# A change to a kernel

A Trainium2 kernel in raw Bass. Each change is traced through the code before it is run; then its result is given, and at the end why.

## The inputs

From the reference program:

~~~python
kernel_name = 'mk_seq_postln_d2_jaxref_r8_ea76f7'
~~~

The reference program's inputs, by name, type and shape:

~~~text
L0_attn_inputs: float32 [4, 512, 128]
L0_attn_ln_gamma: float32 [128]
L0_attn_ln_beta: float32 [128]
L0_attn_Wq: float32 [16, 16]
L0_attn_bq: float32 [16]
L0_attn_Wk: float32 [16, 16]
L0_attn_bk: float32 [16]
L0_attn_Wv: float32 [16, 16]
L0_attn_bv: float32 [16]
L0_attn_Wp: float32 [16, 16]
L0_attn_u_bias: float32 [8, 16]
L0_attn_v_bias: float32 [8, 16]
L0_attn_Wo: float32 [128, 128]
L0_attn_bo: float32 [128]
L0_ffn_rms_w: float32 [128]
L0_ffn_gate_w: float32 [8, 128]
L0_ffn_W1: float32 [8, 128, 512]
L0_ffn_b1: float32 [8, 512]
L0_ffn_W2: float32 [8, 512, 128]
L0_ffn_b2: float32 [8, 128]
L1_attn_W_in: float32 [128, 512]
L1_attn_b_in: float32 [512]
L1_attn_conv_w: float32 [256, 1, 3]
L1_attn_conv_b: float32 [256]
L1_attn_Wa: float32 [256, 256]
L1_attn_ba: float32 [256]
L1_attn_Wb: float32 [256, 256]
L1_attn_bb: float32 [256]
L1_attn_Wc: float32 [256, 256]
L1_attn_bc: float32 [256]
L1_attn_Wo: float32 [256, 128]
L1_attn_bo: float32 [128]
L1_attn_gamma: float32 [128]
L1_attn_beta: float32 [128]
L1_ffn_router_w: float32 [128, 14]
L1_ffn_w1: float32 [14, 128, 256]
L1_ffn_b1: float32 [14, 256]
L1_ffn_w2: float32 [14, 256, 128]
L1_ffn_b2: float32 [14, 128]
~~~

## The kernel

This version passes the check below. Parts that the changes do not touch are left out, as marked.

~~~python
from contextlib import ExitStack
import numpy as np
import concourse.bass as bass
from concourse import mybir
from concourse.alu_op_type import AluOpType as ALU
F32 = mybir.dt.float32
I32 = mybir.dt.int32
U32 = mybir.dt.uint32
ACT = mybir.ActivationFunctionType
AX = mybir.AxisListType
P = 128
B, S, D = 4, 512, 128
TB = S // P
NTOK = B * TB
H, DH = 8, 16
HG = 4
# ... lines 17 to 20 left out
INNER = 256
NC = INNER // P
RING = 3
HP = 32
# ... lines 25 to 53 left out
COL_B, WIDE_B = columns(FIELDS_E)
COL_R, WIDE_R = columns(FIELDS_R)
def plan_attention():
    jobs, plan = [], []
# ... lines 58 to 95 left out
    for b in range(B):
# ... lines 97 to 105 left out
        at(base + 31, ("job", "logits", b))
        at(base + 32, ("job", "rank", b))
        at(base + 33, ("scatter", b))
    plan += [("score", 0), ("exp", 0, 0), ("exp", 0, 1), ("score", 1)]
    for s in range(STEPS + 2 * per + 2):
        if s < STEPS:
            plan.append(("turn", s, 0))
        if TB <= s < STEPS + TB:
            plan.append(("values", s // TB - 1, s % TB))
            if (s // TB - 1) % 2 == 1 and s % TB == TB - 1:
                plan.append(("ctx", (s // TB - 1) // 2))
        if s < STEPS:
            plan.append(("turn", s, 1))
        if s + 1 < STEPS:
            plan += [("exp", s + 1, 0), ("exp", s + 1, 1)]
        for e in later.pop(s, []):
            put(e)
        if s + 2 < STEPS:
            plan.append(("score", s + 2))
    assert not later, later
    return jobs, plan
def plan_after_experts(l, steps_of=lambda b: [("normed", b)]):
    plan = [("sum", 0)]
    for b in range(1, B + 1):
        if b < B:
            plan.append(("sum", b))
# ... lines 132 to 158 stand in the diff
    power = {e: k + 1 for k, e in enumerate(e for e in plan if e[0] in ("stats", "post", "rms"))}
    variance = {e: k + 1 for k, e in enumerate(e for e in plan if e[0] in ("stats", "post"))}
    middle = plan_recurrence()
    final = plan_after_experts(1)
# ... lines 163 to 169 stand in the diff
    out_view = out.rearrange("b (t p) d -> p (b t) d", p=P)
    with ExitStack() as ctx:
        def sb(name, shape, dt=F32):
            return ctx.enter_context(nc.sbuf_tensor(name, shape, dt))
        def sem(name):
            return ctx.enter_context(nc.semaphore(name))
        banks = ctx.enter_context(nc.psum_tensor("banks", [P, 8, 512], F32))
        bank = [banks[:, i, :] for i in range(8)]
        ca = sb("ca", [P, WIDE_A])
        cb = sb("cb", [P, WIDE_B])
        def A(name, rows=slice(None)):
            at, w = COL_A[name]
            return ca[rows, at:at + w]
        def C(name, a=0, n=None, rows=slice(None)):
            at, w = COL_B[name]
            return cb[rows, at + a:at + a + (w - a if n is None else n)]
        QW = S + 1
# ... lines 187 to 195 left out
            return v
        ka, kb, qb, qa = by_batch(S), by_batch(S), by_batch(S), by_batch(QW)
        wp1 = arena1[:, 0:E1 * WW1]
        wbuf = arena1[:, E1 * WW1:E1 * WW1 + RING * WW].rearrange("p (r w) -> p r w", r=RING)
# ... lines 200 to 207 stand in the diff
        att = arena2[:, E0 * WW0:E0 * WW0 + ATT2]
        arena3 = sb("arena3", [P, 2 * 2 * TB * S])
        probT = arena3[:, :].rearrange("p (r j t q) -> p r j t q", r=2, j=HG, t=TB)
        cr2 = arena3[:, 0:WIDE_R]
        def R(name, a=0, n=None, rows=slice(None)):
            at, w = COL_R[name]
            return cr2[rows, at + a:at + a + (w - a if n is None else n)]
        xa = sb("xa", [P, NTOK, D])
        xbw = sb("xb", [P, NTOK, DW])
        xcw = sb("xc", [P, NTOK, DW])
        xb, xc = xbw[:, :, 0:D], xcw[:, :, 0:D]
        z = sb("z", [P, TB, D])
        xnT = sb("xnT", [P, QW])
# ... lines 221 to 229 left out
        t2 = sb("t2", [P, S])
        t3 = sb("t3", [P, S])
        work = sb("work", [P, 4 * S])
        prob = work[:, :].rearrange("p (r k) -> p r k", r=4)
        hT = work[:, 0:RING * F0].rearrange("p (r f) -> p r f", r=RING)
# ... lines 235 to 240 stand in the diff
        wqT = t3[:, 0:P]
        sel = t2[:, 0:HG * DH]
        wo = sb("wo", [P, D])
# ... lines 244 to 253 left out
        xnT2 = sb("xnT2", [P, S])
        zeros = sb("zeros", [P, DW])
        lg = sb("lg", [P, NTOK * E1])
# ... lines 257 to 259 left out
        own_flat, upto_flat, run = (sb(n, [P, E1 * each]) for n in ("own", "upto_tile", "run"))
# ... lines 261 to 269 left out
        xTs = t2[:, 0:RING * P].rearrange("p (r q) -> p r q", r=RING)
        rec_at = [0]
        def rec(*dims):
            n = int(np.prod(dims))
            v = arena2[:, rec_at[0]:rec_at[0] + n]
# ... lines 275 to 288 stand in the diff
        s_ct = sem("s_ct")
        s_cb = sem("s_cb")
        s_w0 = sem("s_w0")
# ... lines 292 to 305 left out
        s_v = sem("s_v")
# ... lines 307 to 325 left out
        s_cr = sem("s_cr")
# ... lines 327 to 330 left out
        s_gath = [[sem(f"s_gath{l}_{b}") for b in range(B)] for l in range(2)]
        s_xload = [[sem(f"s_xload{l}_{r}") for r in range(RING)] for l in range(2)]
        s_ystore = [[sem(f"s_ystore{l}_{r}") for r in range(RING)] for l in range(2)]
        s_xT = [sem(f"s_xT{l}") for l in range(2)]
        s_xTs = [sem(f"s_xTs{l}") for l in range(2)]
        s_wb = [sem(f"s_wb{l}") for l in range(2)]
        s_h = [sem(f"s_h{l}") for l in range(2)]
        s_act = [sem(f"s_act{l}") for l in range(2)]
# ... lines 339 to 346 stand in the diff
        s_conv = sem("s_conv")
        s_rs = sem("s_rs")
        s_uf = sem("s_uf")
        s_u = sem("s_u")
        s_rg = sem("s_rg")
        s_ract = sem("s_ract")
        s_bu = sem("s_bu")
        s_scan = sem("s_scan")
        s_cy = sem("s_cy")
        s_ro = sem("s_ro")
# ... lines 357 to 360 left out
        DA, PT, CTX, JOB = bank[4], bank[5], bank[6], bank[7]
# ... lines 362 to 365 left out
        early = {"pem": PT, "wqT": bank[4], "fold": CTX, "bias": PT, "zT": JOB, "k": bank[2], "t1": bank[3], "t2": bank[0], "corr": bank[1]}
        n_early = 9
        job_bank = [early[j[0]] if k < n_early else JOB for k, j in enumerate(jobs)]
# ... lines 369 to 378 left out
        def _(eng):
# ... lines 380 to 383 left out
            eng.dma_start(cb[:, :], cb_in[:, 0:WIDE_B]).then_inc(s_cb, 16)
# ... lines 385 to 423 left out
        def _(eng):
# ... lines 425 to 441 left out
            def scatter(l, b, rows_from):
# ... lines 443 to 447 left out
            for e in plan:
# ... lines 449 to 491 left out
                elif kind == "delta":
# ... lines 493 to 497 left out
                    eng.tensor_tensor(delta[:, i, :, :], A("ident").unsqueeze(1).broadcast_to([P, HG, P]),
                                      corr[:, b % 2, i, g * HG:(g + 1) * HG].unsqueeze(2).broadcast_to([P, HG, P]),
                                      ALU.mult).then_inc(s_delta, 1)
                elif kind == "post":
# ... lines 502 to 504 left out
                    eng.tensor_scalar(dev[:, 0, :], mv[:, 1, :, 1], 1.0, 1e-5, ALU.mult, ALU.add).then_inc(s_gstep, 1)
# ... lines 506 to 511 left out
                elif kind == "rms":
                    eng.wait_ge(s_pow, power[("post", b)])
                    eng.tensor_tensor(rstd[:, 3, :], dev[:, 0, :], rstd[:, 1, :], ALU.mult).then_inc(s_gstep, 1)
                    steps[0] += 1
                    eng.wait_ge(s_gstep, steps[0])
                    eng.tensor_tensor(rstd[:, 3, :], rstd[:, 3, :], rstd[:, 2, :], ALU.mult).then_inc(s_pow, 1)
                elif kind == "post2" and b < B - 1:
                    eng.wait_ge(s_pow, power[("post", b)])
                    for t in range(TB):
                        eng.tensor_scalar(xb[:, b * TB + t, :], xb[:, b * TB + t, :], mv[:, 1, t, 0:1],
                                          rstd[:, 1, t:t + 1], ALU.subtract, ALU.mult).then_inc(s_x1, 1)
            nvar = len(variance)
            def results(l, nt):
                def tokens(m, r, turn):
                    eng.wait_ge(s_xload[l][r], 16 * (turn + 1))
                    eng.tensor_copy(back[:, m:m + 1], xt[:, r, D:DW].bitcast(I32)).then_inc(s_back[l], 1)
                def store(m, r):
                    eng.wait_ge(s_yb[l], m + 1)
                    eng.wait_ge(s_back[l], m + 1)
                    eng.indirect_dma_start(ys[l][:, :], bass.IndirectOffsetOnAxis(ap=back[:, m:m + 1], axis=0),
                                           yb[:, r, :], None, bounds_check=B * S - 1, oob_is_err=False)\
# ... lines 533 to 542 left out
            def both_deviations(b):
                tiles = slice(b * TB, (b + 1) * TB)
                eng.wait_ge(s_var, nvar + place_of[(0, "sum", b)])
                eng.wait_ge(s_gstep, steps[0])
                eng.tensor_scalar(rstda[:, 0, tiles], mva[:, 0, tiles, 1], 1.0, 1e-5, ALU.mult, ALU.add).then_inc(s_gstep, 1)
                eng.tensor_scalar(rstda[:, 1, tiles], mva[:, 0, tiles, 1], 1.0 + 1e-5, 1e-10, ALU.mult, ALU.add)\
                   .then_inc(s_gstep, 1)
                steps[0] += 2
                eng.wait_ge(s_gstep, steps[0])
# ... lines 552 to 558 stand in the diff
                elif kind == "sum":
                    both_deviations(b)
                elif kind == "out":
                    deviations(0, kind, b, 0)
                elif kind == "u":
                    for c in range(NC):
# ... lines 565 to 581 stand in the diff
                    deviations(1, kind, b, 0)
        @block.scalar
        def _(eng):
            for kind, *w in plan:
                if kind == "exp":
# ... lines 587 to 591 left out
                    eng.activation(prob[:, r, :], bank[r], ACT.Exp, bias=nmax[:, s % 2, jj:jj + 1]).then_inc(s_exp, 1)
                elif kind == "turn":
                    s, jj = w
                    _, _, v, i, j0 = place_of_step(s)
# ... lines 596 to 598 left out
                    eng.activation(probT[:, v % 2, j0 + jj, :, i % 2 * P:(i % 2 + 1) * P], PT.rearrange("p (t q) -> p t q", t=TB),
                                   ACT.Copy).then_inc(s_pTs, 1)
                elif kind == "ctx":
# ... lines 602 to 605 left out
                    eng.activation(cxr, CTX, ACT.Copy).then_inc(s_cx, 1)
                elif kind == "job" and jobs[w[0]][0] in by_act:
# ... lines 608 to 610 left out
                    if name == "wqT":
                        eng.activation(wqT, job_bank[k][:, 0:P], ACT.Copy).then_inc(s_outa, 1)
                    elif name == "fold":
                        eng.activation(wo[:, :], bank[4][:, P:2 * P], ACT.Copy).then_inc(s_wo, 1)
                        eng.activation(wt[:, :], job_bank[k], ACT.Copy).then_inc(s_outa, 1)
                    elif name == "zT":
                        if b:
                            eng.wait_ge(s_job, number[("t2", b - 1, NG - 1)] + 1)
                        eng.activation(xnT[:, 0:S], job_bank[k], ACT.Identity, bias=A("beta"), scale=A("gamma"))\
                           .then_inc(s_outa, 1)
                    else:
                        if b:
                            eng.wait_ge(s_job, number[("out", b - 1)] + 1)
                        eng.activation(cxT, job_bank[k], ACT.Copy).then_inc(s_outa, 1)
            def router_exp(l, E):
                eng.wait_ge(s_pick[l], B)
                eng.activation(lg[:, 0:NTOK * E], lg[:, 0:NTOK * E], ACT.Exp).then_inc(s_rte, 1)
            def experts(l, nt, F, func):
                CH = F // P
                def tile(m, r, first):
# ... lines 631 to 633 left out
                    for c in range(CH):
                        eng.activation(hT[:, r, c * P:(c + 1) * P], bank[r][:, c * P:(c + 1) * P], func,
                                       bias=wbuf[:, r, 2 * F + c:2 * F + c + 1]).then_inc(s_act[l], 1)
                for m in range(2 * RING):
                    tile(m, m % RING, m < RING)
                with eng.Fori(2, nt // RING) as it:
                    for r in range(RING):
# ... lines 641 to 682 stand in the diff
        def _(eng):
            ident = A("ident")
            eng.wait_ge(s_ca, 16)
            def warm(n, into):
                for _ in range(n):
                    eng.matmul(into, ident, ca[:, 0:512], start=True, stop=True)
            def ranks(l, b, into):
                E = (E0, E1)[l]
# ... lines 691 to 693 left out
                mm = eng.matmul(into_te, C("ones"), upto_tile[:, 0:E, 0:TB].rearrange("p e t -> p t e"),
                                start=False, stop=True)
                if b == B - 1:
                    mm = eng.matmul(into[:, TB * E:(TB + 1) * E], C("ones"), upto_tile[:, 0:E, TB], start=True, stop=True)
                return mm
            used = {}
            for kind, *w in plan:
                if kind == "score":
                    s = w[0]
                    b, g, _, i, j0 = place_of_step(s)
# ... lines 704 to 717 left out
                    def diagonal(jj):
                        rows = slice(HP * (j0 + jj), HP * (j0 + jj + 1))
                        return eng.matmul(DA[:, jj * P:(jj + 1) * P], qa[rows, r, g, mine], ka[rows, r, g, mine],
                                          start=True, stop=True)
                    def before(jj):
                        rows = slice(HP * (j0 + jj), HP * (j0 + jj + 1))
# ... lines 724 to 726 left out
                    def behind(jj):
                        rows = slice(HP * (j0 + jj), HP * (j0 + jj + 1))
# ... lines 729 to 737 left out
                elif kind == "turn":
# ... lines 739 to 742 left out
                    for t in range(TB):
                        mm = eng.transpose(PT[:, t * P:(t + 1) * P], prob[:, 2 * (s % 2) + jj, t * P:(t + 1) * P], ident)
                    mm.then_inc(s_pT, 1)
                elif kind == "values":
# ... lines 747 to 754 left out
                    for j in range(HG):
                        h = g * HG + j
                        mm = eng.matmul(CTX[HP * j:HP * (j + 1), 2 * P * hh:2 * P * (hh + 1)],
# ... lines 758 to 760 left out
                elif kind == "job":
# ... lines 762 to 769 left out
                    if name == "pem":
                        mm = eng.matmul(bk[:, 0:H], A("wp"), A("pem"), start=True, stop=True)
                    elif name == "wqT":
# ... lines 773 to 776 left out
                        mm = eng.transpose(bk[:, 0:P], A("wq"), ident)
                    elif name == "fold":
                        eng.wait_ge(*after("wqT", 0))
                        for n, m in enumerate(("m1_0", "m2_0", "m1_1", "m2_1")):
                            mm = eng.matmul(bk[:, n * P:(n + 1) * P], wqT, A(m), start=True, stop=True)
                    elif name == "bias":
# ... lines 783 to 787 left out
                        mm = eng.matmul(bk[:, 4 + H:4 + 2 * H], colB, pm1[:, :], start=True, stop=True)
                    elif name == "zT":
                        eng.wait_ge(s_z, TB * (a[0] + 1))
                        for t in range(TB):
                            mm = eng.transpose(bk[:, t * P:(t + 1) * P], z[:, t, :], ident)
                    elif name == "k":
                        eng.wait_ge(*after("zT", a[0]))
                        mm = eng.matmul(bk, A(f"wk{a[1]}"), xnT[:, 0:S], start=True, stop=True)
                    elif name == "v":
                        eng.wait_ge(*after("zT", a[0]))
                        for t in range(TB):
                            mm = eng.matmul(bk[:, t * D:(t + 1) * D], xnT[:, t * P:(t + 1) * P],
                                            A("wv").rearrange("p (h d) -> p h d", h=H)[:, :, 0:DH],
                                            start=True, stop=True)
                    elif name in ("t1", "t2"):
# ... lines 803 to 806 left out
                        mm = eng.matmul(bk, wt[:, n * P:(n + 1) * P], xnT[:, 0:S], start=True, stop=True)
                    elif name == "corr":
# ... lines 809 to 811 left out
                        for t in range(TB):
                            mm = eng.matmul(bk[:, t * H:(t + 1) * H], xnT[:, t * P + 1:(t + 1) * P + 1],
                                            few[:, 4:4 + H], start=True, stop=True)
                    elif name == "ctxT":
                        eng.wait_ge(s_cx, a[0] + 1)
                        for t in range(TB):
                            mm = eng.transpose(bk[:, t * P:(t + 1) * P], cxr[:, t * P:(t + 1) * P], ident)
                    elif name == "cxT":
                        eng.wait_ge(*after("ctxT", NG * a[0] + NG - 1))
                        for t in range(TB):
                            mm = eng.transpose(bk[:, t * P:(t + 1) * P], cxq[:, t, :], ident)
                    elif name == "out":
                        eng.wait_ge(*after("cxT", a[0]))
                        eng.wait_ge(s_wo, 1)
                        for t in range(TB):
                            mm = eng.matmul(bk[:, t * D:(t + 1) * D], cxT[:, t * P:(t + 1) * P], wo[:, :],
                                            start=True, stop=True)
                    elif name == "xT":
                        eng.wait_ge(s_xn2, TB * (a[0] + 1))
                        for t in range(TB):
                            mm = eng.transpose(bk[:, t * P:(t + 1) * P], xc[:, a[0] * TB + t, :], ident)
                    elif name == "logits":
                        eng.wait_ge(*after("xT", a[0]))
                        eng.wait_ge(s_cb, 16)
                        for t in range(TB):
                            mm = eng.matmul(bk[:, t * E0:(t + 1) * E0], xnT2[:, t * P:(t + 1) * P], C("gate"),
                                            start=True, stop=True)
                    elif name == "rank":
                        mm = ranks(0, a[0], bk)
                    mm.then_inc(s_job, 1)
# ... lines 842 to 844 left out
            def experts(l, nt, F):
                CH = F // P
                def transpose(m, r, it):
# ... lines 848 to 850 left out
                    eng.transpose(bank[6][:, 0:P], xt[:, r, 0:D], ident).then_inc(s_xT[l], 1)
                def hidden(m, r, first):
# ... lines 853 to 856 left out
                    for c in range(CH):
                        mm = eng.matmul(bank[r][:, c * P:(c + 1) * P], wbuf[:, r, c * P:(c + 1) * P], xTs[:, r, :],
                                        start=True, stop=True)
                    mm.then_inc(s_h[l], 1)
                def result(m, r, first):
# ... lines 862 to 864 left out
                    for c in range(CH):
                        mm = eng.matmul(bank[3 + r][:, 0:D], hT[:, r, c * P:(c + 1) * P],
                                        wbuf[:, r, F + c * D:F + (c + 1) * D], start=(c == 0), stop=(c == CH - 1))
                    mm.then_inc(s_y[l], 1)
# ... lines 869 to 877 left out
                        hidden(it * RING + (r - 1), (r - 1) % RING, False)
                        result(it * RING + (r - 2), (r - 2) % RING, False)
                hidden(nt - 1, RING - 1, False)
# ... lines 881 to 924 stand in the diff
                    for t in range(TB):
# ... lines 926 to 938 stand in the diff
        def _(eng):
            last = [None]
            tally = {}
            def count(s):
                tally[s.name] = tally.get(s.name, 0) + 1
                last[0] = (s, tally[s.name])
                return s
            def own():
                eng.wait_ge(*last[0])
# ... lines 948 to 957 left out
            def stats(rows, half_, sem_out):
                own()
                for t in range(TB):
                    eng.bn_stats(st[:, t, :], rows(t)).then_inc(count(s_v), 1)
# ... lines 962 to 969 left out
            def choose(l, b, logits, freed):
                E = (E0, E1)[l]
                N = TB * E
                K = (C, R)[l]
# ... lines 974 to 978 left out
                eng.tensor_reduce(top, by_tile(logits, E), AX.X, ALU.max).then_inc(count(s_v), 1)
# ... lines 980 to 983 left out
                eng.scalar_tensor_tensor(out=pick[:, 0:N], in0=part, scalar=0.0, in1=K(f"rev{l}", 0, N),
                                         op0=ALU.is_ge, op1=ALU.mult).then_inc(count(s_v), 1)
# ... lines 986 to 991 left out
                eng.tensor_tensor_scan(upto_flat[:, 0:E * each], run[:, 0:E * each], own_flat[:, 0:E * each], 0.0,
                                       ALU.mult, ALU.add).then_inc(count(s_pick[l]), 1)
            def put_in_place(l, b, found, freed):
                E = (E0, E1)[l]
# ... lines 996 to 1006 left out
            def tabulate(l, totals, nt, width):
                E = (E0, E1)[l]
# ... lines 1009 to 1014 left out
                held = t3[0:1, 0:nt * E].rearrange("p (m e) -> p m e", e=E)
# ... lines 1016 to 1050 left out
            for kind, *w in plan:
# ... lines 1052 to 1123 left out
                elif kind == "job" and jobs[w[0]][0] not in by_act:
# ... lines 1125 to 1173 left out
                    elif name == "ctxT":
                        b, g = divmod(a[0], NG)
                        rows = bk.rearrange("p (t j d) -> p t j d", t=TB, j=HG)
# ... lines 1177 to 1198 left out
            def experts(l, nt, F, width, wp):
# ... lines 1200 to 1205 left out
                def turned(m, r, first):
# ... lines 1207 to 1209 left out
                    eng.tensor_copy(xTs[:, r, :], bank[6][:, 0:P]).then_inc(s_xTs[l], 1)
                def result(m, r, turn, first):
                    eng.wait_ge(s_y[l], m + 1)
                    if not first:
                        eng.wait_ge(s_ystore[l][r], turn * 16)
                    eng.wait_ge(s_wb[l], m + 1)
                    eng.tensor_tensor(yb[:, r, :], bank[3 + r][:, 0:D], wbuf[:, r, 2 * F + F // P:width], ALU.add)\
# ... lines 1217 to 1231 left out
            def stats_of(rows, k, tiles):
                own()
                for t in tiles:
                    eng.bn_stats(sta[:, t, :], rows[:, t, :]).then_inc(count(s_v), 1)
# ... lines 1236 to 1238 left out
            def normed_of(dst, rows, k, tiles, sem_each, stat=0):
                own()
                for t in tiles:
                    eng.tensor_scalar(dst(t), rows[:, t, :], mva[:, stat, t, 0:1], rstda[:, k, t:t + 1],
                                      ALU.subtract, ALU.mult).then_inc(count(sem_each), 1)
            def returned(l, b, tiles):
                eng.wait_ge(s_gath[l][b], 16)
                own()
                for t in tiles:
                    eng.scalar_tensor_tensor(out=xc[:, t, :], in0=xa[:, t, :], scalar=sm[:, 4, t:t + 1],
                                             in1=xb[:, t, :], op0=ALU.mult, op1=ALU.add).then_inc(count(s_v), 1)
                stats_of(xc, 0, tiles)
            npow = len(power)
# ... lines 1252 to 1262 stand in the diff
                    returned(0, b, tiles)
                elif kind == "normed":
                    eng.wait_ge(s_pow, npow + place_of[(0, "sum", b)])
                    normed_of(lambda t: xb[:, t, :], xc, 0, tiles, s_v)
# ... lines 1267 to 1310 stand in the diff
                    eng.scalar_tensor_tensor(out=xb[:, b * TB:(b + 1) * TB, :], in0=xb[:, b * TB:(b + 1) * TB, :],
                                             scalar=2.0, in1=bank[7][:, :].rearrange("p (t d) -> p t d", t=TB),
                                             op0=ALU.mult, op1=ALU.add).then_inc(count(s_res), 1)
                    stats_of(xb, 0, tiles)
# ... lines 1315 to 1326 stand in the diff
                elif kind == "rank":
                    eng.wait_ge(s_turn, turn[(kind, b)])
                    put_in_place(1, b, bank[6], s_took)
            tabulate(1, bank[6][0:1, TB * E1:(TB + 1) * E1], NT1, WW1)
            gates(1, E1)
            experts(1, NT1, F1, WW1, wp1)
            for kind, b in final:
                tiles = range(b * TB, (b + 1) * TB)
                if kind == "sum":
                    returned(1, b, tiles)
                elif kind == "normed":
                    eng.wait_ge(s_pow, npow + place_of[(1, "sum", b)])
                    normed_of(lambda t: xc[:, t, :], xc, 0, tiles, s_fin)
def kernel(**inputs):
# ... lines 1341 to 1345 left out
    div = np.exp(np.arange(0, D, 2, dtype=f32) * f32(-np.log(10000.0) / D)).astype(np.float64)
# ... lines 1347 to 1419 left out
    def experts(w1, b1, w2, b2):
        E, _, F = w1.shape
# ... lines 1422 to 1434 left out
~~~

## The check

Each version is built for the chip and then run in the instruction-level simulator with its race detector on. The run must end, and the outputs must be finite and agree with the reference within bounds. A version can fail by a data race, a semaphore race, a deadlock, NaN or inf, wrong values, a read of memory that it has not written, or a refusal by the build. The simulator fills memory that was never written with NaN and refuses most reads of bytes that still belong to an earlier tile. The race detector takes semaphore waits and drains, with what follows from them, as order. Queue order serves between TensorE's matmuls and transposes, except in the row-tile case below; on another engine it does not order a compute instruction's write after an earlier compute instruction's read, whatever the distance. It also counts as data races, when nothing orders them, two engines on one PSUM bank and 32-partition quadrant, reads included; two matmuls from different row tiles of one tiling mode into one bank and quadrant; and two Pool instructions in which different Q7 cores both read or both write the same 16 partitions, the cores being counted from each operand's start partition. A wait on an engine's compute instruction covers its earlier compute instructions. Most reads of SBUF or PSUM bytes last written under another tensor's name are refused, padding included.

## Change 1, to the kernel above

~~~diff
--- before.py
+++ after.py
@@ -132,27 +132,17 @@
         plan += steps_of(b - 1)
     return plan
 def plan_recurrence():
-    head = {0: [("z", 0), ("in", 0), ("normed", 0)], 1: [("conv", 0), ("normed", 1)], 2: [("normed", 2)],
-            3: [("normed", 3)]}
-    plan = plan_after_experts(0, lambda b: head[b])
-    for b in range(B + 1):
-        if b + 1 < B:
-            plan += [("z", b + 1), ("in", b + 1)]
-        if b < B:
-            plan += [("u", b)]
-        if b >= 1:
-            plan += [("out", b - 1)]
-        if b < B:
-            plan += [("gate", b)]
-        if b + 1 < B:
-            plan += [("conv", b + 1)]
-        if b >= 1:
-            plan += [("x3", b - 1), ("router", b - 1)]
-        if b < B:
-            plan += [("scan", b)]
-        if b >= 1:
-            plan += [("logits", b - 1), ("rank", b - 1), ("scatter", b - 1)]
-    return plan
+    return [
+        ("sum", 0), ("sum", 1), ("z", 0), ("turn", 0), ("in", 0), ("normed", 0), ("z", 1), ("turn", 1), ("sum", 2),
+        ("conv", 0), ("sc", 0), ("sg", 0), ("in", 1), ("u", 0), ("z", 2), ("turn", 2), ("conv", 1), ("sc", 1), ("sg", 1),
+        ("gate", 0, 0), ("normed", 1), ("u", 1), ("sum", 3), ("gate", 0, 1), ("scan", 0, 0), ("normed", 2), ("z", 3),
+        ("in", 2), ("sg", 2), ("scan", 0, 1), ("turn", 3), ("conv", 2), ("gate", 1, 0), ("sc", 2), ("u", 2), ("out", 0),
+        ("gate", 1, 1), ("scan", 1, 0), ("x3", 0), ("router", 0), ("normed", 3), ("in", 3), ("sg", 3), ("conv", 3),
+        ("scan", 1, 1), ("logits", 0), ("gate", 2, 0), ("sc", 3), ("u", 3), ("rank", 0), ("scatter", 0), ("out", 1),
+        ("gate", 2, 1), ("scan", 2, 0), ("x3", 1), ("router", 1), ("scan", 2, 1), ("logits", 1), ("gate", 3, 0),
+        ("rank", 1), ("scatter", 1), ("out", 2), ("gate", 3, 1), ("scan", 3, 0), ("x3", 2), ("router", 2),
+        ("scan", 3, 1), ("logits", 2), ("rank", 2), ("out", 3), ("scatter", 2), ("x3", 3), ("router", 3), ("logits", 3),
+        ("rank", 3), ("scatter", 3)]
 def build(nc, x_in, ca_in, ct_in, cb_in, wp0_in, wp1_in, out):
     jobs, plan = plan_attention()
     number = {j: k for k, j in enumerate(jobs)}
@@ -163,7 +153,10 @@
     order = [(0, *e) for e in middle if e[0] in ("sum", "out")]
     order += [(1, *e) for e in final if e[0] == "sum"]
     place_of = {e: k + 1 for k, e in enumerate(order)}
-    turn = {e: k + 1 for k, e in enumerate(e for e in middle if e[0] in ("in", "router", "logits", "rank"))}
+    turn = {e: k + 1 for k, e in enumerate(e for e in middle if e[0] in ("turn", "router", "logits", "rank"))}
+    copied = {e: k + 1 for k, e in enumerate(e for e in turn if e[0] in ("turn", "router"))}
+    took = {e: k + 1 for k, e in enumerate(e for e in turn if e[0] in ("logits", "rank"))}
+    event6 = list(turn)
     xs = [nc.dram_tensor(f"regions_{l}", ((E + 1) * REGION, DW), F32, kind="Internal").ap() for l, E in ((0, E0), (1, E1))]
     ys = [nc.dram_tensor(f"returned_{l}", (B * S, D), F32, kind="Internal").ap() for l in range(2)]
     x_view = x_in.rearrange("b (t p) d -> p (b t) d", p=P)
@@ -200,8 +193,7 @@
         def T(name):
             at, w = COL_T[name]
             return ct[:, at:at + w]
-        PJ = S + 2
-        REC = NC * (2 * PJ + 5 * S * 2 + 2 * S)
+        REC = NC * 2 * 7 * S
         ATT2 = 2 * TB * H * HP + TB * HG * P + 3 * S
         arena2 = sb("arena2", [P, max(E0 * WW0 + ATT2, REC)])
         wp0 = arena2[:, 0:E0 * WW0]
@@ -235,6 +227,7 @@
         yb = work[:, RING * F0:RING * (F0 + D)].rearrange("p (r d) -> p r d", r=RING)
         rinv = sb("rinv", [P, TB, HG])
         col = sb("col", [P, 8])
+        cwb = sb("cwb", [P, NC])
         colB = t1[:, 0:P]
         pm1 = sb("pm1", [P, H])
         wt = sb("wt", [P, 4 * P])
@@ -275,14 +268,8 @@
             rec_at[0] += n
             names = "abc"[:len(dims)]
             return v.rearrange(f"p ({' '.join(names)}) -> p {' '.join(names)}", **{k: d for k, d in zip(names, dims)})
-        pj = rec(2, NC, PJ)
-        sg = rec(2, NC, S)
-        uu = rec(2, NC, S)
-        ga = rec(2, NC, S)
-        gb = rec(2, NC, S)
-        gc = rec(2, NC, S)
-        cv = rec(NC, S)
-        sc = rec(NC, S)
+        pj, cv, sg, uu, ga, gb, gc = (rec(2, NC, S) for _ in range(7))
+        xns = (xnT[:, 0:S], t2[:, :])
         assert rec_at[0] <= REC
         s_x = [sem(f"s_xin{k}") for k in range(2)]
         s_ca = sem("s_ca")
@@ -339,8 +326,13 @@
         s_y = [sem(f"s_y{l}") for l in range(2)]
         s_yb = [sem(f"s_yb{l}") for l in range(2)]
         s_z1 = sem("s_z1")
+        s_cwb = sem("s_cwb")
         s_turn = sem("s_turn")
         s_took = sem("s_took")
+        s_copied = sem("s_copied")
+        def free6(e):
+            held = event6[turn[e] - 2]
+            return (s_copied, copied[held]) if held in copied else (s_took, took[held])
         s_rp = sem("s_rp")
         s_rpe = sem("s_rpe")
         s_rsg = sem("s_rsg")
@@ -552,7 +544,7 @@
                 eng.tensor_tensor(rstda[:, :, tiles], rstda[:, :, tiles],
                                   half[:, 0:2 * TB].rearrange("p (k t) -> p k t", k=2), ALU.pow).then_inc(s_pow, 1)
             results(0, NT0)
-            for kind, b in middle:
+            for kind, b, *half_of in middle:
                 r = b % 2
                 if kind == "scatter":
                     scatter(1, b, xbw)
@@ -565,17 +557,14 @@
                         eng.wait_ge(s_uf, NC * b + c + 1)
                         eng.wait_ge(s_rsg, NC * b + c + 1)
                         eng.tensor_tensor(uu[:, r, c, :], uu[:, r, c, :], sg[:, r, c, :], ALU.mult).then_inc(s_u, 1)
-                elif kind == "gate":
-                    for c in range(NC):
-                        eng.wait_ge(s_ract, 3 * (NC * b + c) + 2)
-                        eng.tensor_tensor(gb[:, r, c, :], gb[:, r, c, :], uu[:, r, c, :], ALU.mult).then_inc(s_bu, 1)
                 elif kind == "scan":
-                    for c in range(NC):
-                        eng.wait_ge(s_scan, NC * b + c + 1)
-                        eng.wait_ge(s_ract, 3 * (NC * b + c) + 3)
-                        eng.tensor_tensor(ga[:, r, c, :], ga[:, r, c, :], gc[:, r, c, :], ALU.mult).then_inc(s_cy, 1)
-                        eng.wait_ge(s_cy, 2 * (NC * b + c) + 1)
-                        eng.tensor_tensor(ga[:, r, c, :], ga[:, r, c, :], uu[:, r, c, :], ALU.add).then_inc(s_cy, 1)
+                    c = half_of[0]
+                    n = NC * b + c
+                    eng.wait_ge(s_ract, 3 * n + 1)
+                    eng.tensor_tensor(gb[:, r, c, :], gb[:, r, c, :], uu[:, r, c, :], ALU.mult).then_inc(s_bu, 1)
+                    eng.wait_ge(s_scan, n + 1)
+                    eng.wait_ge(s_ract, 3 * n + 3)
+                    eng.tensor_tensor(ga[:, r, c, :], ga[:, r, c, :], gc[:, r, c, :], ALU.mult).then_inc(s_cy, 1)
             results(1, NT1)
             for kind, b in final:
                 if kind == "sum":
@@ -641,42 +630,48 @@
                         tile(it * RING + r, r, False)
             router_exp(0, E0)
             experts(0, NT0, F0, ACT.Silu)
-            for kind, b in middle:
+            for kind, b, *half_of in middle:
                 r = b % 2
-                if kind == "in":
+                if kind == "turn":
                     eng.wait_ge(s_cr, 16)
+                    eng.wait_ge(s_turn, turn[("turn", b)])
+                    if b >= 2:
+                        eng.wait_ge(s_rp, 2 * NC * (b - 1))
+                    eng.activation(xns[r], bank[6], ACT.Identity, bias=R("beta1"), scale=R("gamma1")).then_inc(s_copied, 1)
+                elif kind == "in":
+                    eng.wait_ge(s_cwb, NC)
                     for c in range(NC):
                         eng.wait_ge(s_rp, 2 * NC * b + c + 1)
                         if b >= 2:
-                            eng.wait_ge(s_conv, NC * (b - 2) + c + 1)
-                        eng.activation(pj[:, r, c, 2:2 + S], bank[c][:, :], ACT.Identity, bias=R("bin", c, 1))\
-                           .then_inc(s_rpe, 1)
+                            eng.wait_ge(s_uf, NC * (b - 2) + c + 1)
+                        eng.activation(pj[:, r, c, :], bank[c], ACT.Identity, bias=R("bin", c, 1)).then_inc(s_rpe, 1)
+                        eng.activation(cv[:, r, c, :], bank[c], ACT.Identity, bias=cwb[:, c:c + 1],
+                                       scale=R("cw", 3 * c + 2, 1)).then_inc(s_rpe, 1)
+                elif kind == "sg":
                     for c in range(NC):
                         eng.wait_ge(s_rp, 2 * NC * b + NC + c + 1)
                         if b >= 2:
                             eng.wait_ge(s_u, NC * (b - 2) + c + 1)
-                        eng.activation(sg[:, r, c, :], bank[NC + c][:, :], ACT.Sigmoid, bias=R("bin", NC + c, 1))\
+                        eng.activation(sg[:, r, c, :], bank[NC + c], ACT.Sigmoid, bias=R("bin", NC + c, 1))\
                            .then_inc(s_rsg, 1)
-                elif kind == "conv":
+                elif kind == "sc":
                     for c in range(NC):
                         eng.wait_ge(s_conv, NC * b + c + 1)
-                        if b >= 1:
-                            eng.wait_ge(s_uf, NC * (b - 1) + c + 1)
-                        eng.activation(sc[:, c, :], cv[:, c, :], ACT.Sigmoid, bias=R("cb", c, 1)).then_inc(s_rs, 1)
+                        eng.activation(pj[:, r, c, :], cv[:, r, c, :], ACT.Sigmoid, bias=R("cb", c, 1)).then_inc(s_rs, 1)
                 elif kind == "gate":
-                    for c in range(NC):
-                        for q, (dst, f, bias) in enumerate(((ga, ACT.Sigmoid, "ba"), (gb, ACT.Sigmoid, "bb"),
-                                                            (gc, ACT.Tanh, "bc"))):
-                            eng.wait_ge(s_rg, 3 * (NC * b + c) + q + 1)
-                            if b >= 2:
-                                if q == 0:
-                                    eng.wait_ge(s_ro, b - 1)
-                                if q == 1:
-                                    eng.wait_ge(s_scan, NC * (b - 2) + c + 1)
-                                if q == 2:
-                                    eng.wait_ge(s_cy, 2 * (NC * (b - 2) + c) + 1)
-                            eng.activation(dst[:, r, c, :], bank[4 + (3 * (NC * b + c) + q) % 2][:, :], f,
-                                           bias=R(bias, c, 1)).then_inc(s_ract, 1)
+                    c = half_of[0]
+                    for q, (dst, f, bias) in enumerate(((gb, ACT.Sigmoid, "bb"), (ga, ACT.Sigmoid, "ba"),
+                                                        (gc, ACT.Tanh, "bc"))):
+                        v = 3 * (NC * b + c) + q
+                        eng.wait_ge(s_rg, v + 1)
+                        if b >= 2:
+                            eng.wait_ge(*((s_scan, NC * (b - 2) + c + 1), (s_ro, b - 1), (s_cy, NC * (b - 2) + c + 1))[q])
+                        eng.activation(dst[:, r, c, :], bank[4 + v % 2], f, bias=R(bias, c, 1)).then_inc(s_ract, 1)
+                elif kind == "router":
+                    eng.wait_ge(s_turn, turn[(kind, b)])
+                    if b:
+                        eng.wait_ge(s_turn, turn[("logits", b - 1)])
+                    eng.activation(xnT2[:, :], bank[6], ACT.Copy).then_inc(s_copied, 1)
             router_exp(1, E1)
             experts(1, NT1, F1, ACT.Gelu)
         @block.tensor
@@ -881,44 +876,45 @@
                 result(nt - 2, RING - 2, False)
                 result(nt - 1, RING - 1, False)
             experts(0, NT0, F0)
-            for kind, b in middle:
+            for kind, b, *half_of in middle:
                 r = b % 2
                 if (kind, b) in turn and turn[(kind, b)] > 1:
-                    eng.wait_ge(s_took, turn[(kind, b)] - 1)
-                if kind == "in":
+                    eng.wait_ge(*free6((kind, b)))
+                if kind == "turn":
                     eng.wait_ge(s_z1, TB * (b + 1))
                     for t in range(TB):
                         mm = eng.transpose(bank[6][:, t * P:(t + 1) * P], z[:, t, :], ident)
                     mm.then_inc(s_turn, 1)
-                    eng.wait_ge(s_took, turn[("in", b)])
+                elif kind == "in":
+                    eng.wait_ge(s_copied, copied[("turn", b)])
                     eng.wait_ge(s_cr, 16)
                     for c in range(2 * NC):
                         if b and c < NC:
-                            eng.wait_ge(s_rpe, NC * (b - 1) + c + 1)
+                            eng.wait_ge(s_rpe, 2 * (NC * (b - 1) + c) + 2)
                         if b and c >= NC:
                             eng.wait_ge(s_rsg, NC * (b - 1) + c - NC + 1)
-                        eng.matmul(bank[c][:, :], R("win", c * P, P), xnT[:, 0:S], start=True, stop=True)\
-                           .then_inc(s_rp, 1)
+                        eng.matmul(bank[c], R("win", c * P, P), xns[r], start=True, stop=True).then_inc(s_rp, 1)
                 elif kind == "gate":
+                    c = half_of[0]
                     eng.wait_ge(s_u, NC * (b + 1))
-                    for c in range(NC):
-                        for q, name in enumerate(("wa", "wb", "wc")):
-                            v = 3 * (NC * b + c) + q
-                            if v >= 2:
-                                eng.wait_ge(s_ract, v - 1)
-                            for k in range(NC):
-                                mm = eng.matmul(bank[4 + v % 2][:, :], R(name, k * INNER + c * P, P), uu[:, r, k, :],
-                                                start=(k == 0), stop=(k == NC - 1))
-                            mm.then_inc(s_rg, 1)
+                    for q, name in enumerate(("wb", "wa", "wc")):
+                        v = 3 * (NC * b + c) + q
+                        if v >= 2:
+                            eng.wait_ge(s_ract, v - 1)
+                        for k in range(NC):
+                            mm = eng.matmul(bank[4 + v % 2], R(name, k * INNER + c * P, P), uu[:, r, k, :],
+                                            start=(k == 0), stop=(k == NC - 1))
+                        mm.then_inc(s_rg, 1)
                 elif kind == "out":
-                    eng.wait_ge(s_cy, 2 * NC * (b + 1))
+                    eng.wait_ge(s_cy, NC * (b + 1))
                     if b:
                         eng.wait_ge(s_res, b)
                     for t in range(TB):
                         eng.matmul(bank[7][:, t * P:(t + 1) * P], ident, R("bo1"), start=True, stop=False)
                         for k in range(NC):
-                            mm = eng.matmul(bank[7][:, t * P:(t + 1) * P], ga[:, r, k, t * P:(t + 1) * P],
-                                            R("wo1", k * D, D), start=False, stop=(k == NC - 1))
+                            for rows in (uu, ga):
+                                mm = eng.matmul(bank[7][:, t * P:(t + 1) * P], rows[:, r, k, t * P:(t + 1) * P],
+                                                R("wo1", k * D, D), start=False, stop=(k == NC - 1 and rows is ga))
                     mm.then_inc(s_ro, 1)
                 elif kind == "router":
                     eng.wait_ge(s_x3, TB * (b + 1))
@@ -926,13 +922,13 @@
                         mm = eng.transpose(bank[6][:, t * P:(t + 1) * P], xb[:, b * TB + t, :], ident)
                     mm.then_inc(s_turn, 1)
                 elif kind == "logits":
-                    eng.wait_ge(s_took, turn[("router", b)])
+                    eng.wait_ge(s_copied, copied[("router", b)])
                     for t in range(TB):
                         mm = eng.matmul(bank[6][:, t * E1:(t + 1) * E1], xnT2[:, t * P:(t + 1) * P], R("router"),
                                         start=True, stop=True)
                     mm.then_inc(s_turn, 1)
                 elif kind == "rank":
-                    eng.wait_ge(s_took, turn[("logits", b)])
+                    eng.wait_ge(s_took, took[("logits", b)])
                     ranks(1, b, bank[6]).then_inc(s_turn, 1)
             experts(1, NT1, F1)
         @block.vector
@@ -1252,11 +1248,10 @@
             tabulate(0, JOB[0:1, TB * E0:(TB + 1) * E0], NT0, WW0)
             gates(0, E0)
             experts(0, NT0, F0, WW0, wp0)
-            for r in range(2):
-                for c in range(NC):
-                    own()
-                    eng.memset(pj[:, r, c, 0:2], 0.0).then_inc(count(s_v), 1)
-            for kind, b in middle:
+            eng.wait_ge(s_cr, 16)
+            for c in range(NC):
+                eng.tensor_tensor(cwb[:, c:c + 1], R("cw", 3 * c + 2, 1), R("bin", c, 1), ALU.mult).then_inc(count(s_cwb), 1)
+            for kind, b, *half_of in middle:
                 r = b % 2
                 tiles = range(b * TB, (b + 1) * TB)
                 if kind == "sum":
@@ -1267,44 +1262,35 @@
                 elif kind == "z":
                     eng.wait_ge(s_pow, npow + place_of[(0, "sum", b)])
                     if b:
-                        eng.wait_ge(s_turn, turn[("in", b - 1)])
+                        eng.wait_ge(s_turn, turn[("turn", b - 1)])
                     normed_of(lambda t: z[:, t - b * TB, :], xc, 1, tiles, s_z1)
-                elif kind == "in":
-                    eng.wait_ge(s_cr, 16)
-                    eng.wait_ge(s_turn, turn[("in", b)])
-                    if b:
-                        eng.wait_ge(s_rp, 2 * NC * b)
-                    eng.tensor_scalar(xnT[:, 0:S], bank[6][:, :], R("gamma1"), R("beta1"), ALU.mult, ALU.add)\
-                       .then_inc(count(s_took), 1)
                 elif kind == "conv":
                     for c in range(NC):
-                        eng.wait_ge(s_rpe, NC * b + c + 1)
-                        if b:
-                            eng.wait_ge(s_rs, NC * (b - 1) + c + 1)
+                        eng.wait_ge(s_rpe, 2 * (NC * b + c) + 2)
                         own()
-                        eng.tensor_scalar(cv[:, c, :], pj[:, r, c, 0:S], R("cw", 3 * c, 1), None, ALU.mult)\
-                           .then_inc(count(s_v), 1)
-                        for k in (1, 2):
+                        for k in (1, 0):
+                            late = 2 - k
+                            eng.scalar_tensor_tensor(out=cv[:, r, c, late:S], in0=pj[:, r, c, 0:S - late],
+                                                     scalar=R("cw", 3 * c + k, 1), in1=cv[:, r, c, late:S],
+                                                     op0=ALU.mult, op1=ALU.add)\
+                               .then_inc(count(s_v if k else s_conv), 1)
                             own()
-                            eng.scalar_tensor_tensor(out=cv[:, c, :], in0=pj[:, r, c, k:k + S],
-                                                     scalar=R("cw", 3 * c + k, 1), in1=cv[:, c, :],
-                                                     op0=ALU.mult, op1=ALU.add)\
-                               .then_inc(count(s_conv if k == 2 else s_v), 1)
                 elif kind == "u":
                     for c in range(NC):
                         eng.wait_ge(s_rs, NC * b + c + 1)
                         if b >= 2:
-                            eng.wait_ge(s_cy, 2 * NC * (b - 1))
+                            eng.wait_ge(s_bu, NC * (b - 1))
                             eng.wait_ge(s_rg, 3 * NC * (b - 1))
-                        own()
-                        eng.scalar_tensor_tensor(out=uu[:, r, c, :], in0=cv[:, c, :], scalar=R("cb", c, 1),
-                                                 in1=sc[:, c, :], op0=ALU.add, op1=ALU.mult).then_inc(count(s_uf), 1)
+                            eng.wait_ge(s_ro, b - 1)
+                        eng.scalar_tensor_tensor(out=uu[:, r, c, :], in0=cv[:, r, c, :], scalar=R("cb", c, 1),
+                                                 in1=pj[:, r, c, :], op0=ALU.add, op1=ALU.mult).then_inc(count(s_uf), 1)
                 elif kind == "scan":
-                    for c in range(NC):
-                        eng.wait_ge(s_bu, NC * b + c + 1)
-                        own()
-                        eng.tensor_tensor_scan(ga[:, r, c, :], ga[:, r, c, :], gb[:, r, c, :], 0.0, ALU.mult, ALU.add)\
-                           .then_inc(count(s_scan), 1)
+                    c = half_of[0]
+                    n = NC * b + c
+                    eng.wait_ge(s_bu, n + 1)
+                    eng.wait_ge(s_ract, 3 * n + 2)
+                    eng.tensor_tensor_scan(ga[:, r, c, :], ga[:, r, c, :], gb[:, r, c, :], 0.0, ALU.mult, ALU.add)\
+                       .then_inc(count(s_scan), 1)
                 elif kind == "out":
                     eng.wait_ge(s_ro, b + 1)
                     own()
@@ -1315,12 +1301,6 @@
                 elif kind == "x3":
                     eng.wait_ge(s_pow, npow + place_of[(0, "out", b)])
                     normed_of(lambda t: xb[:, t, :], xb, 0, tiles, s_x3)
-                elif kind == "router":
-                    eng.wait_ge(s_turn, turn[(kind, b)])
-                    if b:
-                        eng.wait_ge(s_turn, turn[("logits", b - 1)])
-                    own()
-                    eng.tensor_copy(xnT2[:, :], bank[6][:, :]).then_inc(count(s_took), 1)
                 elif kind == "logits":
                     eng.wait_ge(s_turn, turn[(kind, b)])
                     choose(1, b, bank[6][:, 0:TB * E1], s_took)
~~~

### Trace

1. Hunks in order.
- `plan_recurrence` becomes a literal list with `turn`, `sc`, `sg` items and `gate`/`scan` split per half.
- `turn` is re-keyed; `copied`, `took` and `event6` are added.
- REC becomes NC\*2\*7\*S. `pj` loses its pad, `cv` gains two slots, `sc` disappears. `xns` is (xnT, t2).
- New SBUF `cwb`; new semaphores `s_cwb`, `s_copied`; new helper `free6`.
- Pool: `gb*uu` moves into scan, and the add of `uu` goes.
- ACT: takes the bank 6 copies, writes `pj` and `cv`, and puts the sigmoid into `pj`. Gate order is gb, ga, gc.
- PE: new waits; `out` multiplies both `uu` and `ga`.
- Vector: memsets go, `cwb` is made, conv has two steps, and several `own()` calls go.

2. Is the plan complete? Each of sum, z, turn, in, normed, conv, sc, sg, u, out, x3, router, logits, rank, scatter occurs for b=0..3, and gate and scan for all eight (b, c). The sums come as 0,1,2,3 and all precede `("out", 0)`; `place_of` is built from `middle`, which Pool also walks, so it matches the order of Pool's s_pow. Three-element items unpack through `*half_of`. `(kind, b) in turn` matches only two-element events. The printed loops over `final` still see pairs.

3. Bank 6. The events run turn 0,1,2,3, then router, logits, rank for each b. For turn 1 the held event is turn 0, so `free6` gives (s_copied, 1). Router 0 gives (s_copied, 4), logits 0 gives (s_copied, 5), rank 0 gives (s_took, 1), and router 1 gives (s_took, 2). Last, rank 3 gives (s_took, 7). Each semaphore has one incrementing engine, ACT or Vector. PE therefore never writes bank 6 beside its reader. Turn 0 skips the wait, but s_z1 comes from Vector after its experts' reads of that bank.

4. `xns`. ACT writes slot r after `s_turn`, and for b>=2 after `s_rp >= 4(b-1)`. For b=2 that is 4, all of in 0; for b=3 it is 8, all of in 1. PE reads after `s_copied`. t2 also held `xTs`, read by PE in experts 0. Turn 1's s_turn comes from a later PE instruction, and a wait covers the earlier ones. Experts 1 write t2 again on Vector long after in 3, which Vector has seen through s_ro. Whether `choose` uses t2 is in left-out lines; logits 0 follows in 3 on PE anyway.

5. Layout. Seven views of 2\*2\*512 = 2048 elements make 14336, equal to REC, so the assert holds. Old REC was 14344. `cwb` adds 8 bytes per partition. Growth is tiny and the total cannot be formed.

6. `cwb` inputs. Vector waits `s_cr >= 16`, then writes two separate columns, and ACT waits `s_cwb >= 2`. That wait also orders ACT's first writes into arena2 after Vector's expert-phase accesses. Pool's earlier ones are covered through s_pow, s_z1 and s_turn.

7. Conv arithmetic. ACT computes cv = cw2\*x + cw2\*bin = cw2\*(x+bin). Vector adds w1\*pj[t-1] for t>=1 and w0\*pj[t-2] for t>=2. The old pad of zeros gave the same sums. The scale and bias are [P,1] operands, which ACTIVATE accepts.

8. Does sc overwrite `pj` too soon? Vector waits `s_rpe >= 2(2b+c)+2`, which is both ACT writes. Step k=1 increments s_v, `own()` waits, and k=0 increments s_conv. ACT sc waits `s_conv >= 2b+c+1`, so both reads of pj are done. Vector u waits s_rs. Its removed `own()` is matched by the `own()` after k=0 in conv, which covers cv. Reuse by in 2 and in 3 waits `s_uf >= 2(b-2)+c+1`, after cv and pj are read.

9. Banks 0 to 3. For bank c<2, PE waits `s_rpe >= 2(2(b-1)+c)+2`: for b=1, c=0 this is 2, both ACT reads. Banks 2 and 3 wait s_rsg of b-1. The sg items 0, 1, 2 precede in 1, 2, 3, so no cycle forms. sg 2 and 3 wait s_u of u 0 and u 1, both earlier in the plan.

10. Gates. v = 6b+3c+q; PE waits `s_ract >= v-1`, freeing the bank v-2 used. Order wb, wa, wc matches gb, ga, gc. ACT reuse for b>=2: gb waits s_scan, which follows the scan's read of gb. ga waits s_ro b-1, following out b-2. gc waits s_cy 2(b-2)+c+1, now one increment per half. For b=2, c=1 these are 2, 1, 2; for b=3, c=0 they are 3, 2, 3. Each names the right producer.

11. Scan. Pool waits s_ract 3n+1 (gb), and its own earlier uu write is ordered through s_u, PE and ACT. Vector waits s_bu n+1 and s_ract 3n+2 (ga). Pool then waits s_scan n+1 and s_ract 3n+3 (gc). The lost `own()` guards nothing, since ga's last writer is ACT and any older Vector access reaches it through those waits.

12. `uu` has three readers now: PE gate, Pool scan, PE out. Vector u b>=2 waits s_bu 2(b-1), s_rg 6(b-1), s_ro b-1. All three are covered, and Pool's multiplication waits s_uf.

13. Does `s_ro` deadlock u 2? In the plan `("u", 2)` precedes `("out", 0)`, and Vector waits s_ro>=1 there. PE does nothing in u. Before out 0 it runs turn 3 and gate 1,0, needing z 3, copied 3 and s_u 4, all earlier. Out 0 needs s_cy>=2, from Pool's scan 0,0 and 0,1, which precede u 2. PE therefore gets there with Vector still waiting.

14. The same for u 3, waiting s_ro>=2 ahead of out 1. Between them PE has rank 0 and, earlier, gate 2,0. Rank 0 needs s_took 1 from Vector's logits 0, earlier than u 3. Gate 2,0 needs s_u 6 and ACT's gate 2,0, whose waits are s_scan 1, s_ro 1, s_cy 1. Out 1 needs s_cy 4 and s_res 1, both from before u 3. No cycle. ACT gate 3,0 needs s_ro 2, and out 1 comes earlier in the plan.

15. Out. For each t, the bias matmul starts a group and four more add to it; only k=1 with ga stops. The groups are consecutive, so a `first_mm` clearing the bank's bits (the Trainium skill, PSUM page) hits only finished groups. (ga\*gc + uu)@wo equals the sum of the two products. Bank 7 is reused after s_res.

16. z and xb. z b waits for turn b-1's transposes. Each normed b precedes out b, and `own()` in `normed_of` and out orders xb on Vector. Router copies on ACT wait for the previous logits before overwriting xnT2.

17. Weighing. No access was found without order, and no wait needs a later item that depends on it. The riskiest access is Vector's overwrite of uu while out b-2 now reads it; `eng.wait_ge(s_ro, b - 1)` closes it, and steps 13 and 14 show that wait is met. What remains is hidden code and SBUF room. The forecast is a pass.

Verdict before the run: it passes the check (chance of passing: 88 in 100).

### Result

The version passed the check. It also gave the right result on a Trainium2 chip.

## Why change 1 passed

A near version failed with a data race:

~~~text
RaceCondition: Single-core race (core 0)
READ(lg) without proper synchronization with prior op WRITE(lg) which is DVE instruction #618, but this READ is only synchronized with DVE instructions through #617.
Prior Instruction I-6470 : DVE TensorTensor wait:S[s_v]>=268 out=[dt.float32@lg_set:[[224, 128], [1, 56]]] in=[dt.float32@banks_set+3072:[[4096, 128], [1, 56]], dt.float32@sm_set:[[96, 128], [1, 4], [0, 14]]] op=AluOpType.subtract  update:S[s_took]++1
[cut]
~~~

From that version to this one:

~~~diff
--- before.py
+++ after.py
@@ -155,4 +155,7 @@
     place_of = {e: k + 1 for k, e in enumerate(order)}
     turn = {e: k + 1 for k, e in enumerate(e for e in middle if e[0] in ("turn", "router", "logits", "rank"))}
+    copied = {e: k + 1 for k, e in enumerate(e for e in turn if e[0] in ("turn", "router"))}
+    took = {e: k + 1 for k, e in enumerate(e for e in turn if e[0] in ("logits", "rank"))}
+    event6 = list(turn)
     xs = [nc.dram_tensor(f"regions_{l}", ((E + 1) * REGION, DW), F32, kind="Internal").ap() for l, E in ((0, E0), (1, E1))]
     ys = [nc.dram_tensor(f"returned_{l}", (B * S, D), F32, kind="Internal").ap() for l in range(2)]
@@ -327,4 +330,8 @@
         s_turn = sem("s_turn")
         s_took = sem("s_took")
+        s_copied = sem("s_copied")
+        def free6(e):
+            held = event6[turn[e] - 2]
+            return (s_copied, copied[held]) if held in copied else (s_took, took[held])
         s_rp = sem("s_rp")
         s_rpe = sem("s_rpe")
@@ -631,5 +638,5 @@
                     if b >= 2:
                         eng.wait_ge(s_rp, 2 * NC * (b - 1))
-                    eng.activation(xns[r], bank[6], ACT.Identity, bias=R("beta1"), scale=R("gamma1")).then_inc(s_took, 1)
+                    eng.activation(xns[r], bank[6], ACT.Identity, bias=R("beta1"), scale=R("gamma1")).then_inc(s_copied, 1)
                 elif kind == "in":
                     eng.wait_ge(s_cwb, NC)
@@ -665,5 +672,5 @@
                     if b:
                         eng.wait_ge(s_turn, turn[("logits", b - 1)])
-                    eng.activation(xnT2[:, :], bank[6], ACT.Copy).then_inc(s_took, 1)
+                    eng.activation(xnT2[:, :], bank[6], ACT.Copy).then_inc(s_copied, 1)
             router_exp(1, E1)
             experts(1, NT1, F1, ACT.Gelu)
@@ -873,5 +880,5 @@
                 r = b % 2
                 if (kind, b) in turn and turn[(kind, b)] > 1:
-                    eng.wait_ge(s_took, turn[(kind, b)] - 1)
+                    eng.wait_ge(*free6((kind, b)))
                 if kind == "turn":
                     eng.wait_ge(s_z1, TB * (b + 1))
@@ -880,5 +887,5 @@
                     mm.then_inc(s_turn, 1)
                 elif kind == "in":
-                    eng.wait_ge(s_took, turn[("turn", b)])
+                    eng.wait_ge(s_copied, copied[("turn", b)])
                     eng.wait_ge(s_cr, 16)
                     for c in range(2 * NC):
@@ -916,5 +923,5 @@
                     mm.then_inc(s_turn, 1)
                 elif kind == "logits":
-                    eng.wait_ge(s_took, turn[("router", b)])
+                    eng.wait_ge(s_copied, copied[("router", b)])
                     for t in range(TB):
                         mm = eng.matmul(bank[6][:, t * E1:(t + 1) * E1], xnT2[:, t * P:(t + 1) * P], R("router"),
@@ -922,5 +929,5 @@
                     mm.then_inc(s_turn, 1)
                 elif kind == "rank":
-                    eng.wait_ge(s_took, turn[("logits", b)])
+                    eng.wait_ge(s_took, took[("logits", b)])
                     ranks(1, b, bank[6]).then_inc(s_turn, 1)
             experts(1, NT1, F1)
~~~

The easiest place to break is Vector's own bookkeeping. `count(s)` tallies only the increments that Vector issues, and `own()` waits for the last tally. That is a completion wait only if no other engine's increments of the same semaphore can meet it first.

In the near version ACT's two bank 6 copies ended in `.then_inc(s_took, 1)`. By logits 0 ACT had raised `s_took` five times, for turn 0 to 3 and router 0. Vector's first `count(s_took)` is the subtract that writes `lg` from bank 6 (`banks_set+3072`, 6 × 512), and its tally is 1. An `own()` after it waits for `s_took >= 1`, which is already met.

The message fits: the write of `lg` is DVE #618 with `update:S[s_took]++1`, and the read is ordered only through #617. The reader is not named. It is likely a later Vector instruction in `choose`, whose lines are partly left out.

Here ACT's copies end in `.then_inc(s_copied, 1)`, so `s_took` has Vector alone and the tally equals its value. `free6`, `copied` and `took` give PE the matching counts. The deciding rule comes from the code (`tally`, `own`) and the message. The Vector page agrees that the DRAIN does not make a same-engine read-after-write safe, so on a chip the near version's read could be stale (not run).

The trace in hindsight. The forecast was right. Step 3 comes closest: it finds one incrementing engine on each of `s_copied` and `s_took` and recounts (s_copied, 4), (s_copied, 5), (s_took, 1), (s_took, 2) and (s_took, 7) correctly. It uses this only for PE's turn on bank 6. No step connects it with `count` and `own()`, where the near version broke, so the main reason is missing. Step 4 left the use of t2 in `choose` to unprinted lines, and step 5 could not form the total space; the pass settles both as doubts for this version. The cycles tested in steps 13 and 14 are settled too, since the run ended.

To carry over. When work moves to another engine while keeping its semaphore, check every self-wait built from a per-engine tally of that semaphore: foreign increments can meet it before the engine's own instruction completes.
